# A change to a kernel

A Trainium2 kernel in raw Bass. Each change is traced through the code before it is run; then its result is given, and at the end why.

## The inputs

From the reference program:

~~~python
kernel_name = 'mk_perceiver_d1_seqx_r2_d4f21a'
~~~

The reference program's inputs, by name, type and shape:

~~~text
x: float32 [1, 512, 512]
ctx_768: float32 [1, 8192, 384]
L0_xattn_Wq: float32 [512, 512]
L0_xattn_bq: float32 [512]
L0_xattn_Wk: float32 [384, 512]
L0_xattn_bk: float32 [512]
L0_xattn_Wv: float32 [384, 512]
L0_xattn_bv: float32 [512]
L0_xattn_Wo: float32 [512, 512]
L0_xattn_bo: float32 [512]
L0_attn_Wq: float32 [512, 512]
L0_attn_Wk: float32 [512, 512]
L0_attn_Wv: float32 [512, 512]
L0_attn_Wo: float32 [512, 512]
L0_ffn_gate_w: float32 [512, 8]
L0_ffn_gate_b: float32 [8]
L0_ffn_w1: float32 [8, 512, 2048]
L0_ffn_b1: float32 [8, 2048]
L0_ffn_w2: float32 [8, 2048, 512]
L0_ffn_b2: float32 [8, 512]
~~~

## The kernel

This version passes the check below. Parts that the changes do not touch are left out, as marked.

~~~python
import numpy as np
import concourse.bass as bass
from concourse import mybir
from contextlib import ExitStack
F32 = mybir.dt.float32
F32R = mybir.dt.float32r
I32 = mybir.dt.int32
ALU = mybir.AluOpType
ACT = mybir.ActivationFunctionType
AX = mybir.AxisListType
P = 128
T, C, CK = 512, 512, 384
N = 8192
H, D = 16, 32
NT = T // P
NC = C // P
NK = CK // P
G, HG = NC, P // D
# ... lines 19 to 23 left out
def bank(ps, i, n=512):
    return ps[:, i * 512:i * 512 + n]
# ... lines 26 to 29 left out
class LayerNorm:
    def __init__(self, s, ctx):
        nc = s.nc
        self.ps, self.eps, self.ident = s.ps, s.eps, s.ident
# ... lines 34 to 40 left out
    def vector_moments(self, dve, before, src, tile=None):
# ... lines 42 to 50 left out
    def vector_normalise(self, dve, before, src, dst):
# ... lines 52 to 54 left out
        for t in range(NT):
            dve.tensor_scalar(dst[:, t, :], src[:, t, :], self.mv[:, t, 0:1], self.rstd[:, t:t + 1],
                              ALU.subtract, ALU.mult).then_inc(self.xn_done, 1)
    def tensor_turn(self, pe, before, src):
        for t in range(NT):
            pe.wait_ge(self.xn_done, before * NT + t + 1)
            for k in range(NC):
                last = pe.transpose(self.ps[:, k * 512 + t * P:k * 512 + t * P + P], src[:, t, k * P:k * P + P],
                                    self.ident[:, :])
                if t == NT - 1:
                    last.then_inc(self.turned, 1)
    def vector_keep(self, dve, before, dst):
        for k in range(0, NC, 2):
            dve.wait_ge(self.turned, before * NC + k + 1)
            dve.tensor_copy(dst[:, k, :], bank(self.ps, k)).then_inc(self.dve_kept, 1)
    def scalar_keep(self, act, before, dst):
        for k in range(1, NC, 2):
            act.wait_ge(self.turned, before * NC + k + 1)
            act.copy(dst[:, k, :], bank(self.ps, k)).then_inc(self.act_kept, 1)
# ... lines 74 to 76 left out
def cross_attention(s, d, wide, oacc, x1, bad):
    nc, ps = s.nc, s.ps
    outer = ExitStack()
    with outer:
        def sb(ctx, name, shape, dt=F32):
            return ctx.enter_context(nc.sbuf_tensor(name, shape, dt))
# ... lines 83 to 85 left out
        qf = x1
        wk = [sb(outer, f"wk_{x}", [P, NK, C], F32R) for x in "hl"]
        wv = [sb(outer, f"wv_{x}", [P, NK, C], F32R) for x in "hl"]
# ... lines 89 to 92 left out
        with ExitStack() as ctx:
# ... lines 94 to 100 left out
            pr = [sb(ctx, f"probs{i}", [P, HG, T]) for i in range(2)]
            ND = 3
            names = ("ctx_loaded", "ch_done", "cl_done", "v_made", "k_made", "v_kept", "kh_kept", "kl_kept",
                     "sa_ready", "sb_ready", "ea_done", "eb_done", "pv_done", "o_kept", "den_dve", "den_pool")
            (ctx_loaded, ch_done, cl_done, v_made, k_made, v_kept, kh_kept, kl_kept,
# ... lines 106 to 116 stand in the diff
                return nc.alloc_sbuf_tensor_at(name, shape, dt, offset=offset)[:, :, :]
            x, xn = [at(n, [P, NT, C], s.wide_at + i * size) for i, n in enumerate(("x_in", "xn1"))]
            wq, xnT = [at(n, [P, NC, C], ks_at + (2 + i) * size) for i, n in enumerate(("wq", "xnT1"))]
            wv_raw, wk_raw = [at(n, [P, NK, C], dacc_at + i * size) for i, n in enumerate(("wv_raw", "wk_raw"))]
            qh, ql = [at(n, [P, G, T], pr_at + i * size, F32R) for i, n in enumerate(("qh", "ql"))]
            SD = 16 * 2 * HG
            def sbank(j):
                return bank(ps, j)
            with nc.Block() as block:
                def ctx_low(pool, b, par, k):
                    pool.wait_ge(ch_done, b * NK + k + 1)
                    pool.tensor_tensor(cl[par][:, k, :], craw[:, k, :], ch[par][:, k, :].bitcast(F32),
                                       ALU.subtract).then_inc(cl_done, 1)
                def stack_q(eng, g, halves, done):
                    eng.wait_ge(q_split, g + 2)
# ... lines 132 to 139 left out
                def _(sp):
# ... lines 141 to 150 left out
                    rows = "(k p) n -> p k n"
                    sp.dma_start(craw[:, :, :], ctxT[:, :, 0:KB]).then_inc(ctx0_in, 16)
                    sp.dma_start(wv_raw, d["Wv"].rearrange(rows, p=P)).then_inc(wv_in, 16)
                    sp.dma_start(wk_raw, d["Wk"].rearrange(rows, p=P)).then_inc(wk_in, 16)
# ... lines 155 to 161 stand in the diff
                    stack_q(sp, 0, (0, 1), q_stacked)
# ... lines 163 to 169 stand in the diff
                            if not (first and par == 0):
                                stack(b, G - 1)
# ... lines 172 to 175 left out
                                    stack(b + 1, g)
                    blocks(0, first=True)
# ... lines 178 to 184 stand in the diff
                    pool.memset(s.ones[:, :], 1.0)
                    pool.memset(dacc[:, :, ND:, :], 0.0).then_inc(den_pool, 1)
# ... lines 187 to 190 left out
                    stack_q(pool, 2, (1,), q_stacked_pool)
                    def blocks(it, last=False):
                        for par in range(2):
                            b = it * 2 + par
                            for i in range(U):
# ... lines 196 to 199 left out
                                pool.tensor_tensor(dacc[:, g, ND:, :], dacc[:, g, ND:, :], pr[i % 2][:, ND:, :],
                                                   ALU.add).then_inc(den_pool, 1)
# ... lines 202 to 208 left out
                def _(pe):
# ... lines 210 to 236 left out
                    def scores(b, i, pair, any_before=True):
# ... lines 238 to 241 left out
                            pe.wait_ge(k_stacked[g], b * SD + SD)
                        for j in (2 * pair, 2 * pair + 1):
# ... lines 244 to 258 stand in the diff
                            last = pe.matmul(bank(ps, g), wq[:, k, g * P:g * P + P], xnT[:, k, :],
                                             start=(k == 0), stop=(k == NC - 1))
                        last.then_inc(q_done, 1)
# ... lines 262 to 264 left out
                    pe.wait_ge(q_stacked, 16 * 3 * HG)
                    pe.wait_ge(q_stacked_pool, 16 * HG)
# ... lines 267 to 301 left out
                def _(act):
                    def keep_v(b, par, g, wait_free):
# ... lines 304 to 306 left out
                        act.copy(vb[par][:, g, :], bank(ps, 6)).then_inc(v_kept, 1)
# ... lines 308 to 324 left out
                    def ctx_high(b, par, k):
                        act.copy(ch[par][:, k, :], craw[:, k, :]).then_inc(ch_done, 1)
                    act.wait_ge(ctx0_in, 16)
# ... lines 328 to 336 stand in the diff
                    keep_v(0, 0, 0, False)
                    keep_kh(0, 0, None)
# ... lines 339 to 375 left out
                def _(dve):
                    def keep_kl(b, g):
                        dve.wait_ge(kh_kept, b * G + g + 1)
                        dve.scalar_tensor_tensor(khl[g % 2][:, 1, :], bank(ps, 7), s.bk[:, g:g + 1],
                                                 khl[g % 2][:, 0, :].bitcast(F32), ALU.add,
                                                 ALU.subtract).then_inc(kl_kept, 1)
                    def keep_o(b, g, n):
# ... lines 383 to 402 stand in the diff
                        dve.tensor_scalar(qf[:, g, :], bank(ps, g), s.bq[:, g:g + 1], float(D) ** -0.5,
                                          ALU.add, ALU.mult).then_inc(q_copied, 1)
                        dve.wait_ge(q_copied, 2 * g + 1)
                        dve.tensor_copy(qh[:, g, :], qf[:, g, :]).then_inc(q_copied, 1)
                        dve.wait_ge(q_copied, 2 * g + 2)
                        dve.tensor_tensor(ql[:, g, :], qf[:, g, :], qh[:, g, :].bitcast(F32),
                                          ALU.subtract).then_inc(q_split, 1)
# ... lines 410 to 412 left out
                    dve.wait_ge(den_cleared, G)
                    def blocks(it, first=False, last=False):
                        for par in range(2):
                            b = it * 2 + par
                            end = last and par == 1
                            for i in range(U):
# ... lines 419 to 434 left out
                                dve.tensor_tensor(dacc[:, g, 0:ND, :], dacc[:, g, 0:ND, :], pr[i % 2][:, 0:ND, :],
                                                  ALU.add).then_inc(den_dve, 1)
# ... lines 437 to 443 left out
def general_keys_values(s, d, kT_d, v_d, even):
    nc, ps = s.nc, s.ps
    with ExitStack() as ctx:
        def sb(name, shape, dt=F32):
            return ctx.enter_context(nc.sbuf_tensor(name, shape, dt))
        def sem(name):
            return ctx.enter_context(nc.semaphore(name))
        wk, wv = sb("g_wk", [P, NK, C]), sb("g_wv", [P, NK, C])
# ... lines 452 to 456 left out
        with nc.Block() as block:
            @block.sync
            def _(sp):
                sp.dma_start(wk[:, :, :], d["Wk"].rearrange("(k p) n -> p k n", p=P)).then_inc(stored, 16)
                sp.dma_start(wv[:, :, :], d["Wv"].rearrange("(k p) n -> p k n", p=P)).then_inc(stored, 16)
                with sp.Fori(0, NB) as b:
                    sp.dma_start(cx[:, :, :], ctxT[:, :, bass.ds(b * KB, KB)]).then_inc(c_in, 16)
                    sp.wait_ge(kv_kept, b * (G + CB) + G + CB)
                    sp.dma_start(kT_d.rearrange("(g p) n -> p g n", p=P)[:, :, bass.ds(b * KB, KB)], kb[:, :, :])\
                      .then_inc(stored, 16)
                    sp.dma_start(v_d.rearrange("(b c p) n -> b p c n", p=P, c=CB)[bass.ds(b, 1)].squeeze(0),
                                 vb[:, :, :]).then_inc(stored, 16)
                sp.wait_ge(stored, NB * 32 + 32)
            @block.tensor
            def _(pe):
                pe.wait_ge(stored, 32)
                with pe.Fori(0, NB) as b:
                    pe.wait_ge(c_in, b * 16 + 16)
                    for g in range(G):
                        for k in range(NK):
                            last = pe.matmul(bank(ps, g), wk[:, k, g * P:g * P + P], cx[:, k, :],
                                             start=(k == 0), stop=(k == NK - 1))
                        last.then_inc(k_made, 1)
                    for c in range(CB):
                        for k in range(NK):
                            last = pe.matmul(bank(ps, 4 + c), cx[:, k, c * P:c * P + P], wv[:, k, :],
                                             start=(k == 0), stop=(k == NK - 1))
                        last.then_inc(v_made, 1)
            @block.gpsimd
            def _(pool):
                pool.memset(even[:, :], 1.0 / N)
            @block.scalar
            def _(act):
                with act.Fori(0, NB) as b:
                    act.wait_ge(stored, b * 32 + 32)
                    for g in range(G):
                        act.wait_ge(k_made, b * G + g + 1)
                        act.activation(kb[:, g, :], bank(ps, g), ACT.Identity, bias=s.bk[:, g:g + 1])\
                           .then_inc(kv_kept, 1)
            @block.vector
            def _(dve):
                with dve.Fori(0, NB) as b:
                    dve.wait_ge(stored, b * 32 + 32)
                    for c in range(CB):
                        dve.wait_ge(v_made, b * CB + c + 1)
                        dve.tensor_copy(vb[:, c, :], bank(ps, 4 + c)).then_inc(kv_kept, 1)
def general_heads(s, d, kT_d, v_d, even, oacc):
    nc, ps = s.nc, s.ps
# ... lines 505 to 507 left out
    with ExitStack() as ctx:
        def sb(name, shape, dt=F32):
            return ctx.enter_context(nc.sbuf_tensor(name, shape, dt))
# ... lines 511 to 519 left out
        (loaded, s_made, s_kept, step, max_done, e_done, p_done, t_made, t_kept, o_made, o_kept, stored, back,
         flag_done, count_made) = \
            [sem("g_" + n) for n in ("loaded", "s_made", "s_kept", "step", "max_done", "e_done", "p_done", "t_made",
# ... lines 523 to 573 left out
            def _(pool):
                pool.memset(mt[:, :], 0.0).then_inc(stored, 32)
            @block.scalar
            def _(act):
                with act.Fori(0, H) as h:
                    with act.Fori(0, NT) as t:
                        r = h * NT + t
                        act.wait_ge(max_done, r + 1)
                        act.activation(sc[:, :], sc[:, :], ACT.Exp, bias=nmx[:, 0:1], accum_out=den[:, 0:1])\
                           .then_inc(e_done, 1)
# ... lines 584 to 628 left out
    nc, ps = s.nc, s.ps
    with ExitStack() as ctx:
        def sb(name, shape, dt=F32):
            return ctx.enter_context(nc.sbuf_tensor(name, shape, dt))
# ... lines 633 to 648 left out
            def _(sp):
                sp.dma_start(wo[:, :, :], d["Wo"].rearrange("(k p) n -> p k n", p=P)).then_inc(wo_in, 16)
                sp.dma_start(bo[:, :], d["bo"].partition_broadcast(P)).then_inc(xb_in, 16)
                sp.dma_start(x[:, :, :], d["x"].rearrange("(t p) c -> p t c", p=P)).then_inc(xb_in, 16)
                for i, n in enumerate("qkvo"):
                    sp.dma_start(s.w[i][:, :, :],
                                 d[f"W{n}T_s"].rearrange("(k p) n -> p k n", p=P)).then_inc(s.w_loaded, 16)
# ... lines 656 to 673 left out
            def _(pool):
                pool.tensor_scalar(mid[:, :, :], oacc[:, :, :], 0.0, 0.0, ALU.mult, ALU.is_equal).then_inc(mid_done, 1)
                pool.wait_ge(xb_in, 32)
                for t in range(NT):
                    pool.tensor_tensor(x[:, t, :], x[:, t, :], bo[:, :], ALU.add).then_inc(out_sum, 1)
# ... lines 679 to 702 left out
            def _(act):
                for g in range(G):
                    act.wait_ge(div_done, g + 1)
                    act.activation(on[:, g, :], on[:, g, :], ACT.Identity, bias=s.bv[:, g:g + 1])\
                       .then_inc(o_ready, 1)
def cross_output(s, d, oacc, x_out):
    nc, ps = s.nc, s.ps
    with ExitStack() as ctx:
        def sb(name, shape, dt=F32):
            return ctx.enter_context(nc.sbuf_tensor(name, shape, dt))
# ... lines 713 to 717 left out
        loaded, o_ready, y_made, out_sum = [sem(n) for n in ("f_loaded", "o_ready", "y_made", "out_sum")]
        with nc.Block() as block:
            @block.sync
            def _(sp):
                sp.dma_start(wo[:, :, :], d["Wo"].rearrange("(k p) n -> p k n", p=P)).then_inc(loaded, 16)
                sp.dma_start(bo[:, :], d["bo"].partition_broadcast(P)).then_inc(loaded, 16)
                sp.dma_start(x[:, :, :], d["x"].rearrange("(t p) c -> p t c", p=P)).then_inc(loaded, 16)
            @block.tensor
            def _(pe):
                pe.wait_ge(loaded, 48)
                pe.wait_ge(o_ready, G)
                for t in range(NT):
                    for g in range(G):
                        last = pe.matmul(bank(ps, t), oacc[:, g, t * P:t * P + P], wo[:, g, :],
                                         start=(g == 0), stop=(g == G - 1))
                    last.then_inc(y_made, 1)
            @block.vector
            def _(dve):
                for t in range(NT):
                    dve.wait_ge(y_made, t + 1)
                    dve.wait_ge(out_sum, t + 1)
                    dve.tensor_tensor(x_out[:, t, :], x[:, t, :], bank(ps, t), ALU.add)
            @block.scalar
            def _(act):
                for g in range(G):
                    act.activation(oacc[:, g, :], oacc[:, g, :], ACT.Identity, bias=s.bv[:, g:g + 1])\
                       .then_inc(o_ready, 1)
            @block.gpsimd
            def _(pool):
                pool.wait_ge(loaded, 48)
                for t in range(NT):
                    pool.tensor_tensor(x[:, t, :], x[:, t, :], bo[:, :], ALU.add).then_inc(out_sum, 1)
def self_attention(s, d, x, x_out):
    nc, ps = s.nc, s.ps
    with ExitStack() as ctx:
        def sb(name, shape, dt=F32):
            return ctx.enter_context(nc.sbuf_tensor(name, shape, dt))
# ... lines 755 to 764 left out
        def eb(name, shape, dt=F32):
            return early.enter_context(nc.sbuf_tensor(name, shape, dt))
        xn_at = next_place(nc)
        xn = eb("xn2", [P, NT, C])
        qf = nc.alloc_sbuf_tensor_at("qf_s", [P, G, T], F32, offset=xn_at)
# ... lines 770 to 773 left out
        wh_done, wl_done, xh_kept, xl_kept = [sem(n) for n in ("wh_done_s", "wl_done_s", "xh_kept", "xl_kept")]
# ... lines 775 to 852 left out
            def _(act):
                act.wait_ge(s.w_loaded, 64)
                act.copy(wh[0][:, :, :], w[0][:, :, :]).then_inc(wh_done, 1)
                s.ln.scalar_roots(act, 1)
                act.copy(wh[1][:, :, :], w[1][:, :, :]).then_inc(wh_done, 1)
                for k in range(NC):
                    act.wait_ge(s.ln.turned, NC + k + 1)
                    act.copy(xnT[0][:, k, :], bank(ps, k)).then_inc(xh_kept, 1)
                act.copy(wh[2][:, :, :], w[2][:, :, :]).then_inc(wh_done, 1)
                for g in range(G):
                    act.wait_ge(proj, 2 * g + 2)
                    act.copy(khl[:, 0, g, :], bank(ps, 2 * g + 1)).then_inc(k_step, 1)
                for t in range(NT):
                    act.wait_ge(proj, 2 * G + t + 1)
                    act.copy(v[:, t, :], bank(ps, t)).then_inc(v_kept, 1)
            @block.sync
            def _(sp):
                sp.dma_start(strip[:, :], d["strip"]).then_inc(strip_in, 16)
                stack_q(sp, 0)
            @block.gpsimd
            def _(pool):
                for i in range(3):
                    pool.wait_ge(wh_done, i + 1)
                    pool.tensor_tensor(wl[i][:, :, :], w[i][:, :, :], wh[i][:, :, :].bitcast(F32), ALU.subtract)\
                        .then_inc(wl_done, 1)
                stack_k(pool, 0)
# ... lines 879 to 888 left out
        with nc.Block() as block:
            @block.sync
            def _(sp):
                stack_q(sp, 2)
                stack_k(sp, 2)
            @block.tensor
            def _(pe):
# ... lines 896 to 916 left out
                def weighted(g):
                    pe.wait_ge(t_kept_a, 2 * (g * HG + HG))
                    pe.wait_ge(t_kept_d, g * HG + HG)
# ... lines 920 to 946 left out
            def _(dve):
                def finish(h):
# ... lines 949 to 951 left out
                    for t in (0, 1, 3):
                        p = sc[h % SR][:, kept[t]:kept[t] + width[t]]
                        dve.tensor_scalar(p, p, rden[:, h, t:t + 1], None, ALU.mult).then_inc(n_done, 1)
                def keep(h):
                    dve.wait_ge(t_made, h + 1)
                    if h >= 2 * HG and h % HG == 0:
                        dve.wait_ge(o_made, h // HG - 1)
# ... lines 959 to 963 left out
                for h in range(H):
# ... lines 965 to 975 left out
                    dve.tensor_scalar(nmx[:, h, :], mx[:, h, :], -1.0, None, ALU.mult).then_inc(nm_done, 1)
# ... lines 977 to 986 left out
                for t in range(NT):
                    dve.wait_ge(y_made, t + 1)
                    dve.tensor_tensor(x_out[:, t, :], x[:, t, :], bank(ps, t), ALU.add).then_inc(x_done, 1)
# ... lines 990 to 992 left out
            def _(act):
                def keep(h):
                    g, j = h // HG, h % HG
                    act.wait_ge(t_made, h + 1)
                    if h >= 2 * HG and h % HG == 0:
                        act.wait_ge(o_made, h // HG - 1)
                    act.copy(pT[g % 2][:, j, 512:512 + 384], ps[:, 1536 + 1024:1536 + 1024 + 384])\
                       .then_inc(t_kept_a, 1)
                    act.copy(pT[g % 2][:, j, 896:1280], ps[:, 1536 + 512:1536 + 512 + 384]).then_inc(t_kept_a, 1)
# ... lines 1002 to 1011 left out
            def _(pool):
                def scale(h):
                    pool.wait_ge(r_done, h + 1)
                    p = sc[h % SR][:, kept[2]:kept[2] + width[2]]
                    pool.tensor_scalar(p, p, rden[:, h, 2:3], None, ALU.mult).then_inc(np_done, 1)
# ... lines 1017 to 1027 left out
def feed_forward(s, d, x, x_out):
    nc, ps = s.nc, s.ps
    E, HID = 8, 2048
    HC = HID // 512
    TILES = T // P + E
    with ExitStack() as ctx:
        def sb(name, shape, dt=F32):
            return ctx.enter_context(nc.sbuf_tensor(name, shape, dt))
# ... lines 1036 to 1042 stand in the diff
        w2 = [sb(f"w2_{i}", [P, 4, C]) for i in range(HC)]
        b1, b2 = sb("b1", [P, HID // P]), sb("b2", [P, C])
        loaded, table_done = sem("r_loaded"), sem("table_done")
# ... lines 1046 to 1054 left out
        with ExitStack() as rc:
# ... lines 1056 to 1063 left out
            (m, sm, rs, m1, i1, m2, i2, v1, v2, es, wt) = S
            sums = rb("sums", [P, E])
            cum = [rb(f"cum{i}", [P, 2 * E]) for i in range(4)]
# ... lines 1067 to 1075 stand in the diff
            with nc.Block() as block:
                @block.sync
                def _(sp):
                    sp.dma_start(gw[:, :, :], d["gate_w"].rearrange("(k p) e -> p k e", p=P)).then_inc(loaded, 16)
# ... lines 1080 to 1085 stand in the diff
                    e = sp.value_load(table[0:1, 0:1], min_val=0, max_val=E - 1)
                    for i in range(WC):
                        sp.dma_start(raw[i][:, :, :], chunk(e, i)).then_inc(w_in[i], 16)
# ... lines 1089 to 1095 stand in the diff
                            last = pe.matmul(ps[:, t * E:t * E + E], xnT[:, k, t * P:t * P + P], gw[:, k, :],
                                             start=(k == 0), stop=(k == NC - 1))
                    last.then_inc(lg_made, 1)
                    pe.wait_ge(oh_ready, 1)
                    pe.matmul(ps[:, 512:512 + NT * E], s.ones[:, :], pre[:, :, :], start=True, stop=False)
                    pe.matmul(ps[:, 512:512 + NT * E], tri[:, :], oh[:, :, :], start=False, stop=True)
                    pe.matmul(ps[:, 1024:1024 + E], s.ones[:, :], sums[:, :], start=True,
                              stop=True).then_inc(rank_made, 1)
                @block.scalar
                def _(act):
                    s.ln.scalar_roots(act, 2)
# ... lines 1107 to 1112 stand in the diff
                    def then(ins):
                        n[0] += 1
                        ins.then_inc(step, 1)
                        dve.wait_ge(step, n[0])
                    s.ln.vector_normalise(dve, 2, x, xn)
                    s.ln.vector_keep(dve, 2, xnT)
                    dve.wait_ge(lg_made, 1)
# ... lines 1120 to 1122 left out
                    dve.tensor_tensor(tmp[:, :, :], lg[:, :, :], row(m), ALU.subtract).then_inc(shifted, 1)
                    dve.wait_ge(exped, 1)
# ... lines 1125 to 1146 left out
                    dve.tensor_tensor(sums[:, :], pre[:, NT - 1, :], oh[:, NT - 1, :], ALU.add).then_inc(oh_ready, 1)
                    then(dve.tensor_tensor(tmp[:, :, :], sco[:, :, :], oh[:, :, :], ALU.mult))
                    then(dve.tensor_reduce(wt[:, :], tmp[:, :, :], AX.X, ALU.add))
                    dve.wait_ge(rank_made, 1)
# ... lines 1151 to 1155 left out
                    for i in range(3):
                        then(dve.tensor_tensor(cum[i + 1][:, E:2 * E], cum[i][:, E:2 * E],
                                               cum[i][:, E - 2 ** i:2 * E - 2 ** i], ALU.add))
# ... lines 1159 to 1161 left out
                    then(dve.tensor_reduce(tabf[:, 0:TILES], cmp[:, :, :], AX.X, ALU.add))
                    then(dve.tensor_scalar(tabf[:, 0:TILES], tabf[:, 0:TILES], float(E - 1), None, ALU.min))
# ... lines 1164 to 1170 stand in the diff
                    then(dve.scalar_tensor_tensor(tmp[:, :, :], base, float(P), rk[:, :, :], ALU.mult, ALU.add))
# ... lines 1172 to 1177 stand in the diff
            def esem(name):
# ... lines 1179 to 1186 stand in the diff
            hT = [eb(f"hT_{i}", [P, HID // P, P], F32R) for i in "hl"]
            y, yh, yl = eb("y", [P, C]), eb("yh", [P, C], F32R), eb("yl", [P, C], F32R)
# ... lines 1189 to 1200 stand in the diff
                mine = [c for c in range(WC) if (c in POOL_LOW) == (i in POOL_LOW)]
                return mine.index(i) + 1
            with nc.Block() as block:
# ... lines 1204 to 1223 left out
                def _(pool):
                    def low(n, i):
                        pool.wait_ge(wh_done, n * WC + i + 1)
                        pool.tensor_tensor(wl[i % WS][:, :, :], raw[i][:, :, :], wh[i % WS][:, :, :].bitcast(F32),
                                           ALU.subtract).then_inc(wl_pool, 1)
# ... lines 1229 to 1237 left out
                    with pool.Fori(0, tiles(pool)) as it:
                        low(it, WC - 1)
                        b1_src, b2_src = biases(bass.ds(it + 1, 1))
                        pool.wait_ge(hf_kept, it * HC + HC)
# ... lines 1242 to 1244 left out
                        pool.wait_ge(y_done, it + 1)
                        pool.dma_start(b2[:, :], b2_src).then_inc(b2_in, 16)
                @block.tensor
# ... lines 1248 to 1258 stand in the diff
                        for m, (a, b) in enumerate(((0, 0), (0, 1), (1, 0))):
                            mm = pe.matmul(out, x[a][:, xcols, :], w[b], start=(first and m == 0),
                                           stop=(last and m == 2))
                        return mm
                    def split_ready(it, i):
# ... lines 1264 to 1274 stand in the diff
                            for q in range(4):
                                last = pe.transpose(ps[:, (2 + i % 2) * 512 + q * P:(2 + i % 2) * 512 + q * P + P],
                                                    hs[i % 2][:, q * P:q * P + P], s.ident[:, :])
                            last.then_inc(ht_made, 1)
                        for i in range(HC):
                            split_ready(it, i)
                            if i < 2:
                                pe.wait_ge(sc_added, it * NT + i + 1)
                            else:
                                pe.wait_ge(h_kept, it * HC + i - 1)
                            for k in range(NC):
                                last = three(bank(ps, i % 2), xg, k, i, k, k == 0, k == NC - 1)
                            last.then_inc(h_made, 1)
                            if i:
                                if i == 1:
                                    pe.wait_ge(sc_added, it * NT + 3)
                                if i - 1 >= 2:
                                    pe.wait_ge(hf_kept, it * HC + i - 2)
                                turn_h(i - 1)
                        pe.wait_ge(hf_kept, it * HC + HC - 2)
# ... lines 1295 to 1308 stand in the diff
                                pe.wait_ge(sc_added, it * NT + NT)
                            for i, part in enumerate((yh, yl)):
                                last = pe.matmul(bank(ps, sc_bank[t]), permT[:, t, :], part[:, :],
                                                 start=(i == 0), stop=(i == 1))
                            last.then_inc(sc_made, 1)
                @block.vector
                def _(dve):
                    def low(n, i):
                        dve.wait_ge(wh_done, n * WC + i + 1)
                        dve.tensor_tensor(wl[i % WS][:, :, :], raw[i][:, :, :], wh[i % WS][:, :, :].bitcast(F32),
                                          ALU.subtract).then_inc(wl_dve, 1)
                    def place(it):
                        for t in range(NT):
# ... lines 1322 to 1338 stand in the diff
                            dve.wait_ge(hf_kept, it * HC + i + 1)
                            dve.tensor_copy(hT[0][:, part, :], hf[i % 2][:, :, :]).then_inc(hh_kept, 1)
# ... lines 1341 to 1351 stand in the diff
                                low(it, HC + i)
                            split_h(i)
                        low(it + 1, 0)
                        dve.wait_ge(w2_used, it * HC + 2 * HC)
                        dve.wait_ge(b2_in, it * 16 + 16)
                        dve.tensor_tensor(y[:, :], bank(ps, 4), b2[:, :], ALU.add).then_inc(y_done, 1)
                        dve.wait_ge(y_done, it + 1)
                        dve.tensor_copy(yh[:, :], y[:, :]).then_inc(yh_done, 1)
                        dve.wait_ge(yh_done, it + 1)
                        dve.tensor_tensor(yl[:, :], y[:, :], yh[:, :].bitcast(F32), ALU.subtract).then_inc(yl_done, 1)
                        keep(it + 1)
                        for t in range(NT):
                            dve.wait_ge(sc_made, it * NT + t + 1)
                            dve.tensor_tensor(x[:, t, :], x[:, t, :], bank(ps, sc_bank[t]), ALU.add)\
                               .then_inc(sc_added, 1)
                        low(it + 1, 2)
                @block.scalar
                def _(act):
                    def high(n, i):
                        act.wait_ge(w_in[i], n * 16 + 16)
                        if i < WS:
                            act.wait_ge(w2_used, n * HC + i + 1)
                        else:
# ... lines 1375 to 1381 stand in the diff
                            act.wait_ge(ht_made, it * HC + i + 1)
# ... lines 1383 to 1387 left out
                            last.then_inc(hf_kept, 1)
                        act.wait_ge(b1_in, it * 16 + 16)
                        for i in range(HC):
                            act.wait_ge(h_made, it * HC + i + 1)
                            act.copy(hs[i % 2][:, :], bank(ps, i % 2)).then_inc(h_kept, 1)
                            high(it, HC + i)
                            if i:
                                if i - 1 >= 2:
                                    act.wait_ge(hl_kept, it * HC + i - 2)
                                relus(i - 1)
                        act.wait_ge(hl_kept, it * HC + HC - 2)
# ... lines 1399 to 1404 stand in the diff
    s = Stage()
    s.nc = nc
    with ExitStack() as ctx:
        def sb(name, shape, dt=F32):
            return ctx.enter_context(nc.sbuf_tensor(name, shape, dt))
        s.ps = ctx.enter_context(nc.psum_tensor("psum", [P, 4096], F32))
        s.ident = sb("ident", [P, P])
# ... lines 1412 to 1414 left out
        s.ones = sb("ones", [P, P])
# ... lines 1416 to 1418 left out
        d["qT_d"] = nc.dram_tensor("qT_d", (C, T), F32).ap()
# ... lines 1420 to 1439 left out
            def _(sp):
                sp.dma_start(out.rearrange("(t p) c -> p t c", p=P), x1[:, :, :]).then_inc(done, 16)
                sp.wait_ge(done, 16)
def kernel(**inputs):
# ... lines 1444 to 1447 left out
    arrays = {
        "x": f("x").reshape(T, C),
        "ctxT": np.ascontiguousarray(f("ctx_768").reshape(N, CK).T),
        "Wq": f("L0_xattn_Wq"), "Wk": f("L0_xattn_Wk"), "Wv": f("L0_xattn_Wv"), "Wo": f("L0_xattn_Wo"),
        "cols": np.ascontiguousarray(np.concatenate([col(f("L0_xattn_b" + n)) for n in "qkv"], axis=1)),
        "bo": f("L0_xattn_bo"),
        "ident": np.eye(P, dtype=np.float32),
        "gate_w": f("L0_ffn_gate_w"), "gate_b": f("L0_ffn_gate_b"),
        "w1": f("L0_ffn_w1"), "w2": f("L0_ffn_w2"), "b2": f("L0_ffn_b2"),
# ... lines 1457 to 1462 stand in the diff
    dist = np.arange(P)[:, None] + (T - P) - np.arange(T)[None, :]
    arrays["strip"] = np.where(dist >= 0, -dist, NEG).astype(np.float32)
    nc = bacc.Bacc("TRN2", target_bir_lowering=False, num_devices=1)
    d = {n: nc.dram_tensor("in_" + n, a.shape, mybir.dt.from_np(a.dtype), kind="ExternalInput").ap()
         for n, a in arrays.items()}
    out = nc.dram_tensor("out", (T, C), F32, kind="ExternalOutput").ap()
# ... lines 1469 to 1471 left out
~~~

## The check

Each version is built for the chip and then run in the instruction-level simulator with its race detector on. The run must end, and the outputs must be finite and agree with the reference within bounds. A version can fail by a data race, a semaphore race, a deadlock, NaN or inf, wrong values, a read of memory that it has not written, or a refusal by the build. The simulator fills memory that was never written with NaN and refuses most reads of bytes that still belong to an earlier tile.

## Change 1, to the kernel above

~~~diff
--- before.py
+++ after.py
@@ -106,11 +106,10 @@
              sa_ready, sb_ready, ea_done, eb_done, pv_done, o_kept, den_dve, den_pool) = \
                 [sem(ctx, n) for n in names]
             k_stacked = [sem(ctx, f"k_stacked{g}") for g in range(G)]
-            names = ("x_in", "ctx0_in", "wv_in", "wk_in", "wq_in", "small_in", "consts", "wvh_done", "wvl_done",
-                     "wkh_done", "wkl_done", "q_done", "q_copied", "q_split", "den_cleared", "q_stacked", "q_stacked_pool",
-                     "q_spilled")
-            (x_in, ctx0_in, wv_in, wk_in, wq_in, small_in, consts, wvh_done, wvl_done,
-             wkh_done, wkl_done, q_done, q_copied, q_split, den_cleared, q_stacked, q_stacked_pool, q_spilled) = \
+            names = ("x_in", "ctx0_in", "wv_in", "wk_in", "wq_in_q_out", "small_in", "consts", "w_high", "w_low",
+                     "q_done", "q_copied", "q_split", "den_cleared", "q_stacked", "q_stacked_pool")
+            (x_in, ctx0_in, wv_in, wk_in, wq_in_q_out, small_in, consts, w_high, w_low,
+             q_done, q_copied, q_split, den_cleared, q_stacked, q_stacked_pool) = \
                 [sem(ctx, n) for n in names]
             size = 4 * G * T
             def at(name, shape, offset, dt=F32):
@@ -155,7 +154,7 @@
                     sp.dma_start(x, d["x"].rearrange("(t p) c -> p t c", p=P)).then_inc(x_in, 16)
                     sp.dma_start(s.ident[:, :], d["ident"]).then_inc(small_in, 16)
                     sp.dma_start(s.cols[:, :], d["cols"]).then_inc(small_in, 16)
-                    sp.dma_start(wq, d["Wq"].rearrange(rows, p=P)).then_inc(wq_in, 16)
+                    sp.dma_start(wq, d["Wq"].rearrange(rows, p=P)).then_inc(wq_in_q_out, 16)
                     load(1)
                     stack(0, 0)
                     stack(0, 1)
@@ -163,7 +162,7 @@
                     stack_q(sp, 2, (0,), q_stacked)
                     for g in range(2, G):
                         stack(0, g)
-                    sp.dma_start(d["qT_d"].rearrange("(g p) n -> p g n", p=P), qf[:, :, :]).then_inc(q_spilled, 16)
+                    sp.dma_start(d["qT_d"].rearrange("(g p) n -> p g n", p=P), qf[:, :, :]).then_inc(wq_in_q_out, 16)
                     def blocks(it, last=False, first=False):
                         for par in range(2):
                             b = it * 2 + par
@@ -178,7 +177,7 @@
                     with sp.Fori(1, NB // 2 - 1) as it:
                         blocks(it)
                     blocks(NB // 2 - 1, last=True)
-                    sp.wait_ge(q_spilled, 16)
+                    sp.wait_ge(wq_in_q_out, 32)
                 @block.gpsimd
                 def _(pool):
                     pool.memset(s.eps[:, :], EPS).then_inc(consts, 1)
@@ -244,15 +243,15 @@
                             last = pe.matmul(sbank(j), ks[:, g, j, c * P:c * P + P], qs[:, j, g, :],
                                              start=True, stop=True)
                         last.then_inc((sa_ready, sb_ready)[pair], 1)
-                    pe.wait_ge(wvl_done, 1)
+                    pe.wait_ge(w_low, 1)
                     product(0, 0, "v", 0, 0, 9)
-                    pe.wait_ge(wkl_done, 1)
+                    pe.wait_ge(w_low, 2)
                     product(0, 0, "k", 0, 0, 9)
                     product(0, 0, "v", 1, 0, 9)
                     product(0, 0, "k", 1, 0, 9)
                     pe.wait_ge(small_in, 32)
                     s.ln.tensor_turn(pe, 0, xn)
-                    pe.wait_ge(wq_in, 16)
+                    pe.wait_ge(wq_in_q_out, 16)
                     s.ln.wait_kept(pe, 0)
                     for g in range(G):
                         for k in range(NC):
@@ -328,9 +327,9 @@
                     for k in range(NK):
                         ctx_high(0, 0, k)
                     act.wait_ge(wv_in, 16)
-                    act.copy(wv[0][:, :, :], wv_raw).then_inc(wvh_done, 1)
+                    act.copy(wv[0][:, :, :], wv_raw).then_inc(w_high, 1)
                     act.wait_ge(wk_in, 16)
-                    act.copy(wk[0][:, :, :], wk_raw).then_inc(wkh_done, 1)
+                    act.copy(wk[0][:, :, :], wk_raw).then_inc(w_high, 1)
                     act.wait_ge(consts, 1)
                     s.ln.scalar_roots(act, 0)
                     act.wait_ge(small_in, 32)
@@ -383,20 +382,19 @@
                         dve.wait_ge(pv_done, n)
                         dve.tensor_tensor(oacc[:, g, :], oacc[:, g, :], bank(ps, 4 + g % 2),
                                           ALU.add).then_inc(o_kept, 1)
-                    dve.wait_ge(wvh_done, 1)
+                    dve.wait_ge(w_high, 1)
                     dve.tensor_tensor(wv[1][:, :, :], wv_raw, wv[0][:, :, :].bitcast(F32), ALU.subtract)\
-                       .then_inc(wvl_done, 1)
-                    dve.wait_ge(wkh_done, 1)
+                       .then_inc(w_low, 1)
+                    dve.wait_ge(w_high, 2)
                     dve.tensor_tensor(wk[1][:, :, :], wk_raw, wk[0][:, :, :].bitcast(F32), ALU.subtract)\
-                       .then_inc(wkl_done, 1)
+                       .then_inc(w_low, 1)
                     dve.wait_ge(x_in, 16)
                     s.ln.vector_moments(dve, 0, x)
                     s.ln.vector_normalise(dve, 0, x, xn)
                     keep_kl(0, 0)
                     keep_kl(0, 1)
                     s.ln.vector_keep(dve, 0, xnT)
-                    dve.wait_ge(wkl_done, 1)
-                    dve.wait_ge(wvl_done, 1)
+                    dve.wait_ge(w_low, 2)
                     for g in range(G):
                         dve.memset(dacc[:, g, 0:ND, :], 0.0).then_inc(den_cleared, 1)
                         dve.wait_ge(q_done, g + 1)
@@ -1036,7 +1034,9 @@
         def sem(name):
             return ctx.enter_context(nc.semaphore(name))
         xn = sb("xn3", [P, NT, C])
+        xh, xl = sb("xs_h", [P, NT, C], F32R), sb("xs_l", [P, NT, C], F32R)
         pos = sb("pos", [P, NT])
+        slot = sb("slot", [P, 1])
         table = sb("table", [1, TILES + 1], I32)
         iota = sb("iota", [P, P])
         w1 = [sb(f"w1_{i}", [P, NC, 512]) for i in range(HC)]
@@ -1067,9 +1067,9 @@
             nt4 = rb("nt4", [P, E, 4])
             cmp = rb("cmp", [P, TILES, E])
             tabf = rb("tabf", [P, TILES + 1])
-            step, lg_made, shifted, exped, rank_made, oh_ready = \
+            step, lg_made, shifted, exped, rank_made, oh_ready, scaled, xh_done = \
                 [rc.enter_context(nc.semaphore(n)) for n in ("r_step", "lg_made", "shifted", "exped", "rank_made",
-                                                             "oh_ready")]
+                                                             "oh_ready", "xw_scaled", "xh_done")]
             def row(t):
                 return t[:, :].unsqueeze(2).broadcast_to([P, NT, E])
             i8 = iota8[:, :].unsqueeze(1).broadcast_to([P, NT, E])
@@ -1080,6 +1080,7 @@
                     sp.dma_start(gb[:, :], d["gate_b"].partition_broadcast(P)).then_inc(loaded, 16)
                     sp.dma_start(tri[:, :], d["tri"]).then_inc(loaded, 16)
                     sp.dma_start(iota[:, :], d["iota"].partition_broadcast(P)).then_inc(loaded, 16)
+                    sp.dma_start(slot[:, :], d["slots"]).then_inc(loaded, 16)
                     sp.dma_start(iota8[:, :], d["iota"][0:E].partition_broadcast(P)).then_inc(loaded, 16)
                     sp.dma_start(iotaT[:, :], d["iota"][0:TILES].partition_broadcast(P)).then_inc(loaded, 16)
                     sp.wait_ge(table_done, 1)
@@ -1089,7 +1090,7 @@
                 @block.tensor
                 def _(pe):
                     s.ln.tensor_turn(pe, 2, xn)
-                    pe.wait_ge(loaded, 96)
+                    pe.wait_ge(loaded, 112)
                     s.ln.wait_kept(pe, 1)
                     for t in range(NT):
                         for k in range(NC):
@@ -1107,6 +1108,14 @@
                     s.ln.scalar_keep(act, 2, xnT)
                     act.wait_ge(shifted, 1)
                     act.activation(ex[:, :, :], tmp[:, :, :], ACT.Exp).then_inc(exped, 1)
+                    for t in range(NT):
+                        act.wait_ge(scaled, t + 1)
+                        act.copy(xh[:, t, :], xn[:, t, :]).then_inc(xh_done, 1)
+                @block.gpsimd
+                def _(pool):
+                    for t in range(2):
+                        pool.wait_ge(xh_done, t + 1)
+                        pool.tensor_tensor(xl[:, t, :], xn[:, t, :], xh[:, t, :].bitcast(F32), ALU.subtract)
                 @block.vector
                 def _(dve):
                     n = [0]
@@ -1164,7 +1173,8 @@
                     then(dve.tensor_scalar(tabf[:, TILES:TILES + 1], cum[3][:, 2 * E - 1:2 * E], 2.0, None, ALU.max))
                     dve.tensor_copy(table[:, :], tabf[0:1, :]).then_inc(table_done, 1)
                     for t in range(NT):
-                        dve.tensor_scalar(xn[:, t, :], xn[:, t, :], wt[:, t:t + 1], None, ALU.mult)
+                        dve.tensor_scalar(xn[:, t, :], xn[:, t, :], wt[:, t:t + 1], None, ALU.mult)\
+                           .then_inc(scaled, 1)
                     base = cum[3][:, E - 1:2 * E - 1].unsqueeze(1).broadcast_to([P, NT, E])
                     then(dve.tensor_scalar(rk[:, :, :], ps[:, 512:512 + NT * E].rearrange("p (t e) -> p t e", e=E),
                                            1.0, None, ALU.add))
@@ -1172,6 +1182,9 @@
                     then(dve.tensor_tensor(tmp[:, :, :], tmp[:, :, :], oh[:, :, :], ALU.mult))
                     then(dve.tensor_reduce(pos[:, :], tmp[:, :, :], AX.X, ALU.add))
                     then(dve.tensor_scalar(pos[:, :], pos[:, :], -1.0, None, ALU.add))
+                    for t in range(2, NT):
+                        dve.wait_ge(xh_done, t + 1)
+                        dve.tensor_tensor(xl[:, t, :], xn[:, t, :], xh[:, t, :].bitcast(F32), ALU.subtract)
         with ExitStack() as ec:
             def eb(name, shape, dt=F32):
                 return ec.enter_context(nc.sbuf_tensor(name, shape, dt))
@@ -1179,8 +1192,10 @@
                 return ec.enter_context(nc.semaphore(name))
             WS = HC
             POOL_LOW = (1, HC - 1, WC - 1)
-            perm = eb("perm", [P, NT, P])
+            perm = eb("perm", [P, NT, P], F32R)
             permT = eb("permT", [P, NT, P], F32R)
+            posB = eb("pos_row", [P, T])
+            xr = eb("xg_rows", [P, C])
             xg = [eb(f"xg_{i}", [P, NC, P], F32R) for i in "hl"]
             hs = [eb(f"hs{i}", [P, 512]) for i in range(2)]
             hf = [eb(f"hf{i}", [P, 4, P]) for i in range(2)]
@@ -1189,12 +1204,13 @@
             wh = [eb(f"wsplit_h{i}", [P, 4, 512], F32R) for i in range(WS)]
             wl = [eb(f"wsplit_l{i}", [P, 4, 512], F32R) for i in range(WS)]
             b1_in, b2_in = esem("b1_in"), esem("b2_in")
-            (wh_done, wl_dve, wl_pool, pos_down, perm_done, xg_made, xgh_kept, xgl_kept, pt_made, pt_kept, h_made,
-             h_kept, ht_made, hf_kept, hh_kept, hl_kept, w2_used, y_done, yh_done, yl_done, sc_made, sc_added) = \
+            (wh_done, wl_dve, wl_pool, pos_down, perm_done, xg_made, xgh_kept, xgl_kept, xr_made, xr_kept, pt_kept, h_made,
+             h_kept, ht_made, hf_kept, hh_kept, hl_kept, w2_used, y_done, yh_done, yl_done, sc_made, sc_added,
+             diag_done, posB_made) = \
                 [esem(n) for n in ("wh_done", "wl_dve", "wl_pool", "pos_down", "perm_done", "xg_made", "xgh_kept",
-                                   "xgl_kept", "pt_made", "pt_kept", "h_made", "h_kept", "ht_made", "hf_kept",
+                                   "xgl_kept", "xr_made", "xr_kept", "pt_kept", "h_made", "h_kept", "ht_made", "hf_kept",
                                    "hh_kept", "hl_kept", "w2_used", "y_done", "yh_done", "yl_done", "sc_made",
-                                   "sc_added")]
+                                   "sc_added", "diag_done", "posB_made")]
             ND = WC - len(POOL_LOW)
             sc_bank = (0, 1, 2, 7)
             def low_order(i):
@@ -1248,11 +1264,16 @@
                 def _(pe):
                     def gather(it):
                         pe.wait_ge(perm_done, it * NT + NT)
+                        for t in range(NT):
+                            for i, part in enumerate((xh, xl)):
+                                last = pe.matmul(bank(ps, 5), perm[:, t, :], part[:, t, :],
+                                                 start=(t == 0 and i == 0), stop=(t == NT - 1 and i == 1))
+                        last.then_inc(xr_made, 1)
+                    def turn_x(it):
+                        pe.wait_ge(xr_kept, it + 1)
                         for k in range(NC):
-                            for t in range(NT):
-                                last = pe.matmul(ps[:, 5 * 512 + k * P:5 * 512 + k * P + P],
-                                                 xn[:, t, k * P:k * P + P], perm[:, t, :],
-                                                 start=(t == 0), stop=(t == NT - 1))
+                            last = pe.transpose(ps[:, 6 * 512 + k * P:6 * 512 + k * P + P], xr[:, k * P:k * P + P],
+                                                s.ident[:, :])
                         last.then_inc(xg_made, 1)
                     def three(out, x, xcols, i, q, first, last):
                         w = (wh[i % WS][:, q, :], wl[i % WS][:, q, :])
@@ -1264,11 +1285,10 @@
                         lows = (wl_pool, len(POOL_LOW)) if i in POOL_LOW else (wl_dve, ND)
                         pe.wait_ge(lows[0], it * lows[1] + low_order(i))
                     gather(0)
+                    pe.wait_ge(diag_done, NT)
+                    pe.matmul(bank(ps, 4), s.ones[:, :], y[:, :], start=True, stop=True).then_inc(posB_made, 1)
+                    turn_x(0)
                     with pe.Fori(0, tiles(pe)) as it:
-                        for t in range(NT):
-                            last = pe.transpose(ps[:, 6 * 512 + t * P:6 * 512 + t * P + P],
-                                                perm[:, t, :], s.ident[:, :])
-                        last.then_inc(pt_made, 1)
                         pe.wait_ge(xgl_kept, it + 1)
                         def turn_h(i):
                             pe.wait_ge(h_kept, it * HC + i + 1)
@@ -1295,14 +1315,16 @@
                         for i in range(HC):
                             if i == 1:
                                 turn_h(HC - 1)
+                            if i == HC - 1:
+                                gather(it + 1)
                             split_ready(it, HC + i)
                             pe.wait_ge(hl_kept, it * HC + i + 1)
                             for q in range(4):
                                 j = 4 * i + q
                                 last = three(bank(ps, 4), hT, j, HC + i, q, j == 0, j == HID // P - 1)
                             last.then_inc(w2_used, 1)
-                        gather(it + 1)
-                        pe.wait_ge(pt_kept, it + 1)
+                        turn_x(it + 1)
+                        pe.wait_ge(pt_kept, it + 2)
                         pe.wait_ge(yl_done, it + 1)
                         for t in range(NT):
                             if t == 3:
@@ -1322,17 +1344,24 @@
                             dve.tensor_scalar(perm[:, t, :], iota[:, :], pos[:, t:t + 1], None, ALU.is_equal)\
                                .then_inc(perm_done, 1)
                     def keep(it):
-                        b5 = bank(ps, 5).rearrange("p (k n) -> p k n", n=P)
+                        turned = bank(ps, 6).rearrange("p (k n) -> p k n", n=P)
                         dve.wait_ge(xg_made, it + 1)
-                        dve.tensor_copy(xg[0][:, :, :], b5).then_inc(xgh_kept, 1)
+                        dve.tensor_copy(xg[0][:, :, :], turned).then_inc(xgh_kept, 1)
                         dve.wait_ge(xgh_kept, it + 1)
-                        dve.tensor_tensor(xg[1][:, :, :], b5, xg[0][:, :, :].bitcast(F32), ALU.subtract)\
+                        dve.tensor_tensor(xg[1][:, :, :], turned, xg[0][:, :, :].bitcast(F32), ALU.subtract)\
                            .then_inc(xgl_kept, 1)
-                    dve.memset(y[:, :], 0.0).then_inc(sc_added, NT)
+                    dve.memset(posB[:, :], 0.0).then_inc(sc_added, NT)
                     place(0)
+                    for t in range(NT):
+                        dve.tensor_scalar(y[:, t * P:t * P + P], s.ident[:, :], pos[:, t:t + 1], None, ALU.mult)\
+                           .then_inc(diag_done, 1)
                     low(0, 0)
+                    dve.wait_ge(sc_added, NT)
+                    dve.wait_ge(posB_made, 1)
+                    dve.tensor_copy(posB[:, :], bank(ps, 4)).then_inc(pt_kept, 1)
                     keep(0)
                     low(0, 2)
+                    dve.wait_ge(pt_kept, 1)
                     with dve.Fori(0, tiles(dve)) as it:
                         def split_h(i):
                             part = slice(4 * i, 4 * i + 4)
@@ -1341,11 +1370,11 @@
                             dve.wait_ge(hh_kept, it * HC + i + 1)
                             dve.tensor_tensor(hT[1][:, part, :], hf[i % 2][:, :, :], hT[0][:, part, :].bitcast(F32),
                                               ALU.subtract).then_inc(hl_kept, 1)
-                        dve.wait_ge(pt_made, it + 1)
-                        dve.tensor_copy(permT[:, :, :], bank(ps, 6).rearrange("p (t n) -> p t n", n=P))\
-                           .then_inc(pt_kept, 1)
+                        dve.tensor_scalar(permT[:, :, :].rearrange("p t n -> p (t n)"), posB[:, :], slot[:, 0:1], None,
+                                          ALU.is_equal).then_inc(pt_kept, 1)
+                        dve.tensor_scalar(slot[:, :], slot[:, :], float(P), None, ALU.add).then_inc(pos_down, 1)
                         dve.tensor_scalar(pos[:, :], pos[:, :], -float(P), None, ALU.add).then_inc(pos_down, 1)
-                        dve.wait_ge(pos_down, it + 1)
+                        dve.wait_ge(pos_down, it * 2 + 2)
                         place(it + 1)
                         for i in range(HC):
                             if i < HC - 1:
@@ -1375,7 +1404,12 @@
                             act.wait_ge(h_made, n * HC + i - HC + 1)
                         act.copy(wh[i % WS][:, :, :], raw[i][:, :, :]).then_inc(wh_done, 1)
                     act.copy(hs[0][:, 0:1], x[:, 0, 0:1]).then_inc(w2_used, HC)
-                    for i in range(HC):
+                    def keep_rows(it):
+                        act.wait_ge(xr_made, it + 1)
+                        act.copy(xr[:, :], bank(ps, 5)).then_inc(xr_kept, 1)
+                    high(0, 0)
+                    keep_rows(0)
+                    for i in range(1, HC):
                         high(0, i)
                     with act.Fori(0, tiles(act)) as it:
                         def relus(i):
@@ -1399,6 +1433,8 @@
                         relus(HC - 1)
                         for i in range(HC):
                             high(it + 1, i)
+                            if i == 2:
+                                keep_rows(it + 1)
 STOP = 3
 DEN_MIN, DEN_MAX = 1e-6, 1e20
 def layer(nc, d, out):
@@ -1457,6 +1493,7 @@
         "b1c": np.ascontiguousarray(f("L0_ffn_b1").reshape(8, -1, P).transpose(0, 2, 1)),
         "tri": np.triu(np.ones((P, P), np.float32), 1),
         "iota": np.arange(P, dtype=np.float32),
+        "slots": np.arange(P, dtype=np.float32).reshape(P, 1),
     }
     for n in "qkvo":
         arrays[f"W{n}T_s"] = np.ascontiguousarray(f(f"L0_attn_W{n}").T)
~~~

### Trace

1. Diff in order.
   - `wq_in` and `q_spilled` become `wq_in_q_out`. `wvh/wkh_done` become `w_high`, and `wvl/wkl_done` become `w_low`.
   - Feed-forward gains `xh`, `xl`, `slot`, a seventh `loaded` DMA, and `scaled` and `xh_done`.
   - The router block gains ScalarE copies and GpSimd/VectorE subtractions.
   - `perm` becomes F32R. `posB` and `xr` are added.
   - `gather` writes rows to bank 5, `keep_rows` moves them to `xr`, and `turn_x` transposes them into bank 6.
   - `permT` is compared from `posB` and `slot`; the row is built through `y` and bank 4. `pt_made` goes.
   - `gather(it + 1)` moves before the last w2 step.
   - Input `slots` is added.

2. Can the q spill meet PE's `wait_ge(wq_in_q_out, 16)`? The spill is issued after `stack_q(sp, 2, (0,), q_stacked)`, which waits `q_split` 4. `q_split` follows `q_done`, and `q_done` follows PE's wait and its matmuls. The second 16 therefore starts only after the first wait has passed. The final wait at 32 needs both. This closes.

3. `w_high` is raised only by two ScalarE copies, V then K, on a strict FIFO. VectorE waits 1 and then 2. `w_low` is raised only by VectorE's two subtractions in the same order, and PE waits 1 for `product(...,"v")` and 2 for "k". Each threshold names one producer.

4. `loaded`: gw, gb, tri, iota, slot, iota8 and iotaT make 7 × 16 = 112, PE's new value. VectorE reads `slot` only in the later block. It has passed `lg_made`, which PE raises after the 112 wait, so `slot` has landed.

5. Router split. VectorE scales `xn[:, t]` and raises `scaled`. ScalarE waits t+1, copies to `xh` and raises `xh_done`. GpSimd does t = 0, 1 after `xh_done` 1, 2; VectorE does t = 2, 3 after 3, 4. No one writes `xn` after its scaling. All operands are in SBUF, legal for GpSimd. Does PE still read unscaled `xn`? Its transposes precede `lg_made`, and VectorE waited on that. The last `xl` writes carry no increment; the next use is past the block end, the same boundary that the unsignalled `x_out` writes of `cross_output` rest on.

6. Values. `perm[token, slot]` stationary with `xh`/`xl[token, C]` moving gives bank 5 = [slot, C], summed over four t and two parts: `start` at (0,0), `stop` at (3,1). One 2 KiB bank holds 512 fp32. `turn_x` transposes four 128-column pieces of `xr` to bank 6 as [c, slot], the layout `xg` needs. Both matmul operands are F32R, written by VectorE, ScalarE or GpSimd as F32R.

7. Position row. `y[:, t*128:...] = ident * pos[:, t]` is a diagonal. Ones times that gives `posB[p, t*128+n] = pos[n, t]` in every partition. On trip `it`, `perm` tests iota == pos − 128·it, and `permT` tests posB == p + 128·it. The two agree on trip 0, trip 5 (640) and the last.

8. Prelude orders. `posB` memset raises `sc_added` by 4, and VectorE waits 4 before overwriting `posB`. PE waits `diag_done` 4 before reading `y`. VectorE waits `posB_made` before reading bank 4 and before any later write of `y`. Is bank 4 rewritten by PE too soon? The first w2 product waits `hl_kept`, a VectorE increment later in its queue than the `posB` copy. VectorE waits `pt_kept` 1 before the compare that reads `posB`.

9. Prelude progress. ScalarE runs `high(0,0)`, allowed by `w2_used` = 4, then waits `xr_made` 1. PE's `gather(0)` needs only `perm_done` 4. VectorE's `low(0,0)` needs `wh_done` 1, already given. `turn_x(0)` waits `xr_kept` 1, and `keep(0)` follows. No cycle.

10. `slot` and `pos` in the loop. The compare reads `slot`, then the next VectorE instruction writes it. ScalarE and VectorE queues are strict FIFO, and the Trainium skill's VectorE page warns that same-engine read-after-write needs a wait. This pair is write-after-read, where the next op does not start until the pipe empties. For read-after-write, the wait on `pos_down` is 2 on trip 0, 4 on trip 1 and 2·it+2 in general, covering both increments before `place` and before the next compare.

11. `permT` overwrite on trip it+1 with `pt_made` gone: the old scatter's reads are finished because VectorE took `sc_made` for all four t. PE's `pt_kept` wait is it+2: prelude 1 plus one per trip gives 2 on trip 0. It matches.

12. `perm` overwrite by `place(it+1)`: PE's `gather(it)` must be over. `keep(it)` waited `xg_made` it+1, raised by `turn_x(it)`, behind `gather(it)` in PE's program order. Closed.

13. Bank 5: `gather(it+1)` overwrites what ScalarE read; PE took `xr_kept` it+1 in `turn_x(it)`. Bank 6: `turn_x(it+1)` overwrites what VectorE read; PE took `xgl_kept` it+1 at trip start. Bank 4 holds an open accumulation during the moved gather, but bank 5 is a different zero region. `xr`: ScalarE rewrites after `xr_made` it+2, later than `turn_x(it)`'s reads on PE.

14. Does the new chain lock? PE at `turn_x(it+1)` needs `xr_kept` it+2. ScalarE reaches it after `high(it+1, 0..2)`, needing `w2_used` 4·it+5..7. The initial 4 plus steps 0, 1 and 2 of this trip give exactly that. Step 3 is not needed. `gather(it+1)` stands before step 3 and needs `perm_done` from the trip's beginning. VectorE has by then done the lows for chunks 4 to 6. The SP reload waits are left out; the raw chunks 0 to 2 of trip `it` were lowered before the hidden layer used them. On the last trip the extra gather yields rows never scattered. No cycle appears.

15. Space in bytes. The function's own: xn, xh, xl 24576; w1, w2 65536; b1, b2 2112; iota, table, pos, slot 584; total 92808. Expert block: perm, permT, posB, xr 8192; xg, hs, hf 12288; hT 16384; y parts 6144; wh, wl 65536; total 108544. Sum 201352, plus ident and ones 1024, plus the live 8192 of x, gives 210568. The limit is 224 − 16 KiB, about 208 KiB, so about 2.3 KB remain for small stage tensors. Whether another 8 KiB tensor such as `oacc` is still alive stands in left-out lines of the layer function. Reuse of `y` for the diagonal suits a tight but fitting total; this stays the main doubt.

16. Weighing: every new wait has a matching count and every bank reuse an ordered reader. The riskiest new access is `gather(it + 1)` over bank 5 inside the w2 loop, closed by `pe.wait_ge(xr_kept, it + 1)`. The remaining risk is a space refusal, not shown by printed lines. The forecast is a pass.

Verdict before the run: it passes the check (chance of passing: 80 in 100).

### Result

The version passed the check.

## Why change 1 passed

A near version failed with a semaphore race:

~~~text
SemaphoreRace: SP (I-123) increments semaphore 142:q_stacked from 192 to 208 and is not ordered after PE (I-920)'s wait for it >= 192, which can be met by SP (I-92) (incremented it to 16), SP (I-93) (incremented it to 32), SP (I-94) (incremented it to 48), SP (I-95) (incremented it to 64), SP (I-96) (incremented it to 80), SP (I-97) (incremented it to 96), SP (I-98) (incremented it to 112), SP (I-99) (incremented it to 128), SP (I-101) (incremented it to 144), SP (I-102) (incremented it to 160), SP (I-103) (incremented it to 176), SP (I-104) (incremented it to 192) and also by SP (I-93) (incremented it to 32), SP (I-94) (incremented it to 48), SP (I-95) (incremented it to 64), SP (I-96) (inc [cut]
~~~

From that version to this one (the hunks that bear on the fault; one other is left out):

~~~diff
--- before.py
+++ after.py
@@ -155,5 +155,5 @@
                     sp.dma_start(s.ident[:, :], d["ident"]).then_inc(small_in, 16)
                     sp.dma_start(s.cols[:, :], d["cols"]).then_inc(small_in, 16)
-                    sp.dma_start(wq, d["Wq"].rearrange(rows, p=P)).then_inc(wq_in, 16)
+                    sp.dma_start(wq, d["Wq"].rearrange(rows, p=P)).then_inc(wq_in_q_out, 16)
                     load(1)
                     stack(0, 0)
@@ -163,5 +163,5 @@
                     for g in range(2, G):
                         stack(0, g)
-                    sp.dma_start(d["qT_d"].rearrange("(g p) n -> p g n", p=P), qf[:, :, :]).then_inc(q_stacked, 16)
+                    sp.dma_start(d["qT_d"].rearrange("(g p) n -> p g n", p=P), qf[:, :, :]).then_inc(wq_in_q_out, 16)
                     def blocks(it, last=False, first=False):
                         for par in range(2):
@@ -178,5 +178,5 @@
                         blocks(it)
                     blocks(NB // 2 - 1, last=True)
-                    sp.wait_ge(q_stacked, 16 * 3 * HG + 16)
+                    sp.wait_ge(wq_in_q_out, 32)
                 @block.gpsimd
                 def _(pool):
@@ -252,5 +252,5 @@
                     pe.wait_ge(small_in, 32)
                     s.ln.tensor_turn(pe, 0, xn)
-                    pe.wait_ge(wq_in, 16)
+                    pe.wait_ge(wq_in_q_out, 16)
                     s.ln.wait_kept(pe, 0)
                     for g in range(G):
~~~

The place where this change could most easily have broken is the spill's move from its own `q_spilled` to a shared counter. In the near version the spill raised `q_stacked`. PE waits for `16 * 3 * HG` = 192 there, made by twelve stacking DMAs of 16. Nothing made the spill wait for PE to pass, and DMAs of one issuing engine need not complete in issue order (DMA page). The spill's 16 could stand in for a missing stacking DMA. The message says this of I-123 (192 to 208) and PE's I-920; I-123 is the spill, judging by its increment.

Here the spill raises `wq_in_q_out`. PE waits for 16 before the q matmuls. These raise `q_done`, VectorE then raises `q_split`, and `stack_q(sp, 2, (0,), q_stacked)` waits `g + 2` = 4 on it before SP issues the spill. The spill therefore starts after PE's wait has passed. `sp.wait_ge(wq_in_q_out, 32)` needs both DMAs. The kernel before the change was protected by the separate `q_spilled`.

The rule behind the message: an increment must be ordered after any wait it could help to meet, or after the increments that the wait counts, unless that wait needs it. On the chip, the near version could let PE read an unstacked slice (not run).

The trace in hindsight. The forecast was right. Step 2 decided it: its chain from PE's wait through `q_done` and `q_split` to the spill is what keeps the shared semaphore safe. One reason, in step 10, is overstated; Recounted: 7 × 16 = 112; `pos_down` 2·it + 2; `pt_kept` it + 2; `w2_used` 4·it + 5 to 7; 92808 + 108544 = 201352 and 210568 bytes in step 15. Step 10 says that the next op does not start until the pipe empties, but the VectorE page adds that an op which is not held starts earlier, so the drain alone does not prove that write-after-read safe. Step 16 names bank 5 as the riskiest access, not the merged semaphore. Steps 14 and 15 rested on left-out lines; the pass settles the doubts about a cycle and about space for the build and simulator.

To carry over. When two DMAs are merged onto one semaphore, check that the later DMA is issued only after the earlier DMA's full increment has been waited for, or after every wait for the lower count has passed, through a chain of waits that starts behind that wait.
